# A change to a kernel

A Trainium2 kernel in raw Bass. Each change is traced through the code before it is run; then its result is given, and at the end why.

## The inputs

From the reference program:

~~~python
kernel_name = 'mk_seq_preln_d1_jaxref_r4_a655c6'
~~~

The reference program's inputs, by name, type and shape:

~~~text
L0_attn_x: float32 [4, 512, 512]
L0_attn_Wq: float32 [512, 512]
L0_attn_bq: float32 [512]
L0_attn_Wk: float32 [512, 512]
L0_attn_bk: float32 [512]
L0_attn_Wv: float32 [512, 512]
L0_attn_bv: float32 [512]
L0_attn_Wbeta: float32 [512, 4]
L0_attn_bbeta: float32 [4]
L0_attn_Walpha: float32 [512, 4]
L0_attn_balpha: float32 [4]
L0_ffn_gate_W_packed: int32 [4096, 256]
L0_ffn_gate_scales: float32 [4096, 16]
L0_ffn_up_W_packed: int32 [4096, 256]
L0_ffn_up_scales: float32 [4096, 16]
L0_ffn_down_W_packed: int32 [512, 2048]
L0_ffn_down_scales: float32 [512, 128]
~~~

## The kernel

This version passes the check below. Parts that the changes do not touch are left out, as marked.

~~~python
from contextlib import ExitStack
import concourse.bass as bass
from concourse import mybir
F32 = mybir.dt.float32
F16 = mybir.dt.float16
I32 = mybir.dt.int32
ALU = mybir.AluOpType
ACT = mybir.ActivationFunctionType
NT = 16
NG = 8
NI = NG * 16
XS = 2.0 ** 9
QS = 2.0 ** 10
WS = 2.0 ** 8
IS = 2.0 ** -2
LS = 2.0 ** 8
CODE = WS * 2.0 ** 14
GK = 0.7978845608028654
CUB = 0.044715
class Waits:
    def __init__(self, eng):
        self.eng, self.seen = eng, {}
    def wait_ge(self, sem, value):
        if self.seen.get(sem.name, 0) < value:
            self.eng.wait_ge(sem, value)
            self.seen[sem.name] = value
class Banks:
    def __init__(self, ring):
        self.ring, self.turn, self.freed = ring, 0, {bank: [] for bank in range(8)}
    def take(self, pe, *free):
        bank = self.ring[self.turn % len(self.ring)]
        self.turn += 1
        for sem, value in self.freed[bank]:
            pe.wait_ge(sem, value)
        self.freed[bank] = free
        return bank
KQ = [(kind, h) for h in range(4) for kind in "kq"]
QKV_EARLY = ([(kind, 0, h) for kind in "kq" for h in range(4)] + [("v", 0, h) for h in range(3)]
             + [("k", 1, 0)])
QKV_FIRST = [("k", 1, 2), ("q", 1, 2), ("k", 1, 3), ("q", 1, 3)]
XP = [(0, 0), (1, 0), (0, 1)]
WORDER = {1: 0, 0: 4, 2: 8}
LA, BETA, CD, TD, W2B = 0, 5, 6, 7, 8
GS = 1.0 / (XS * WS)
G0 = 0
def fills(T):
    b, c = T // 4, T % 4
    out = [QKV_FIRST[c]] if b == 0 else []
    if b in (1, 2):
        out += [(kind, b + 1, h) for kind, h in KQ[2 * c:2 * c + 2]]
    if T + 3 < NT:
        out.append(("v", (T + 3) // 4, (T + 3) % 4))
    return out
def nth(i):
    return i + 1 if i < 32 else (i ^ 1) + 1
def on_pool(i):
    return 8 <= i < 15 and i != 11 or 32 <= i < NI - 2
ILO = {}
for _i in sorted(range(NI), key=nth):
    ILO[_i] = 1 + sum(on_pool(j) == on_pool(_i) for j in ILO)
PRODUCT = {name: n + 1 for n, name in enumerate(("P1", "P5", "P7", "P6", "P4", "P3", "P2"))}
COMBINED = {name: n + 1 for n, name in enumerate(("U2", "U3", "odd", "ends", "even"))}
def pair_base(kind, m, each):
    return each * (2 * (m - 16) + (kind == "up"))
def whi_count(k, nib):
    if k < 12:
        return 2 * k + nib + 1
    g, c = k // 6 - 2, k % 6
    return 24 + 10 * g + (1, 2 + nib, 4, 5 + nib, 7 + nib, 9 + nib)[c]
def wlo_count(k, nib):
    if k < 12:
        return 2 * k + nib + 1
    g, c = k // 6 - 2, k % 6
    return 24 + 6 * g + {0: 1, 2: 2, 4: 3 + nib, 5: 5 + nib}[c]
def pair_count(k):
    return 2 * (k // 6 - 2) + k % 6 // 2 + 1
def block_kernel(nc, x, wqkv, bqk, bv, wab, bab, codes, scales, out):
    with ExitStack() as ctx:
        def sb(name, shape, dt):
            return ctx.enter_context(nc.sbuf_tensor(name, shape, dt))
        def sem(name):
            return ctx.enter_context(nc.semaphore(name))
        X1 = sb("X1", [128, NT, 512], F32)
        XT = sb("XT", [128, 2, 4, NT * 128], F16)
        WR0 = sb("WR0", [128, 2, 12, 512], F16)
        WR1 = sb("WR1", [128, 2, 12, 512], F16)
        REG = sb("REG", [128, 2, 2, 2048], F32)
        vv = sb("vv", [128, 4, 512], F32)
        load = sb("load", [128, 4, 512], I32)
        tb = sb("tb", [128, 512], I32)
        wf = sb("wf", [128, 2, 512], F32)
        fw = sb("fw", [128, 2, 512], F32)
# ... lines 93 to 95 left out
        wab_f = sb("wab_f", [128, 4, 8], F32)
        wab_h = sb("wab_h", [128, 2, 4, 8], F16)
        bst = sb("bst", [128, 2, 6], F32)
        mv = sb("mv", [128, 2, 2], F32)
        rs = sb("rs", [128, 2, 2], F32)
        half = sb("half", [128, 4], F32)
        kn_s = sb("kn_s", [128, 2, 5, 4], F32)
        bigA = sb("bigA", [128, 3072], F32)
        bigB = sb("bigB", [128, 2048], F32)
        bigC = sb("bigC", [128, 1024], F32)
        bigD = sb("bigD", [128, 1280], F32)
        def two(ap):
            return ap.rearrange("p (s n) -> p s n", s=2)
        st, xh = two(bigA[:, 0:1024]), two(bigA[:, 1024:2048])
        lau = bigA[:, 2048:3072].bitcast(F16).rearrange("p (s a n) -> p s a n", s=2, a=2)
        dec, att, kwb = two(bigB[:, 0:1024]), bigB[:, 1024:1536], bigB[:, 1536:2048]
        ident, upper, lower, ones = (bigC[:, 128 * j:128 * j + 128] for j in range(4))
        bvb = bigC[:, 512:1024]
        junk = bigD[:, 0:256].bitcast(mybir.dt.bfloat16)
        sm = bigD[:, 256:832].rearrange("p (a n) -> p a n", a=9)
        z = bigD[:, 832:960].rearrange("p (t g) -> p t g", g=8)
        la_h = two(bigD[:, 960:1024].bitcast(F16))
        lau_t, lower_h = bigD[:, 1024:1088], bigD[:, 1088:1152].bitcast(F16)
        WRX = bigA[:, :].bitcast(F16).rearrange("p (g a s k n) -> p g a s k n", g=2, a=2, s=3, k=2)
        R = [two(bigB[:, 512 * j:512 * j + 512]) for j in range(4)]
        GX = [two(bigD[:, 0:512].bitcast(F16)), two(bigD[:, 512:1024].bitcast(F16))]
        GX = [[two(half_set[:, a, :]) for a in range(2)] for half_set in GX]
        GX.append([two(bigB[:, 256:512].bitcast(F16)), two(bigD[:, 1024:1280].bitcast(F16))])
        raw, scl = [load[:, j, :] for j in (0, 2)], [load[:, j, :].bitcast(F32) for j in (1, 3)]
        vals = {"gate": two(load[:, 2:4, :].rearrange("p a n -> p (a n)").bitcast(F32)), "up": two(bigB[:, 1024:2048])}
        def wide(kind, g, a, j):
            if kind == "up":
                return WRX[:, g % 2, a, j]
            return XT[:, a, 0:2, 512 * j + 256:512 * j + 512] if g % 2 else GX[j][a]
        s5b, tS = bigB[:, 0:256], bigB[:, 512:1024]
        wf2 = two(bigC[:, :])
        TB = [REG[:, b % 2, b // 2, :].bitcast(F16).rearrange("p (a t k n) -> p a t k n", a=2, t=4, k=2)
              for b in range(4)]
        WR = [WR0, WR1]
# ... lines 135 to 141 left out
        PS = [ctx.enter_context(nc.psum_tensor(f"ps{i}", [128, 512], F32)) for i in range(8)]
        def h4(ap):
            return ap.rearrange("p (h t) -> p h t", h=4)
        def tiles(ap, odd):
            return ap.rearrange("p k (u e n) -> p k u e n", u=2, e=2)[:, :, :, odd, :]
        def flat4(ap):
            return ap.rearrange("p (k u n) -> p k u n", k=2, u=2)
        def small4(i, T):
            return sm[:, i, 4 * T:4 * T + 4]
        def slot(i):
            n, j = i // 4, i % 4
            return ihl_r[:, j] if n >= 3 and n % 2 else ihl_s[:, j]
        def pair(i):
            return (PS[2], PS[3]) if i < 12 or i % 2 else (PS[4], PS[5])
        def half_bank(kind, name):
            first = 2 if kind == "gate" else 0
            j, o = {"P1": (first, 0), "P5": (first + 1, 0), "P7": (4, 0), "P6": (5, 0), "P4": (first + 1, 0),
                    "P3": (first, 256), "P2": (first, 0)}[name]
            return PS[j][:, o:o + 256]
        def place(k):
            return k % 2 if k < 12 else 0
        def loaded(k):
            return 32 * (k // 2 + 1 if k < 12 else k - 5)
        u16 = tb[:, :].bitcast(F16)
        s_x = [sem(f"s_in{b}") for b in range(7)]
        s_w = [sem(f"s_w{j}") for j in range(3)]
        s_const, s_out = sem("s_const"), sem("s_out")
        s_chunk = [sem(f"s_chunk{k}") for k in range(2)]
        s_setup = sem("s_setup")
        s_stat = {tag: sem(f"s_stat_{tag}") for tag in ("n1", "n2")}
        s_rstd = {tag: sem(f"s_rstd_{tag}") for tag in ("n1", "n2")}
        s_xh = {tag: sem(f"s_xh_{tag}") for tag in ("n1", "n2")}
        s_turn = {tag: sem(f"s_turn_{tag}") for tag in ("n1", "n2")}
        s_hi = {tag: sem(f"s_hi_{tag}") for tag in ("n1", "n2")}
        s_lo = {tag: sem(f"s_lo_{tag}") for tag in ("n1", "n2")}
        s_logit, s_wabh, s_wab, s_wqh, s_wql = (sem(n) for n in ("s_logit", "s_wabh", "s_wab", "s_wqh", "s_wql"))
        s_mm = {kind: sem(f"s_mm_{kind}") for kind in "qkv"}
        s_qkv = {kind: sem(f"s_{kind}") for kind in "qkv"}
        s_gatev, s_gatea, s_gatep, s_cum = (sem(n) for n in ("s_gatev", "s_gatea", "s_gatep", "s_cum"))
        s_lau, s_D, s_dec, s_mask, s_decw = (sem(n) for n in ("s_lau", "s_D", "s_dec", "s_mask", "s_decw"))
        s_kn, s_S, s_ss, s_kscale = (sem(n) for n in ("s_kn", "s_S", "s_ss", "s_kscale"))
        s_kw, s_attn, s_dl, s_yl, s_yg = (sem(n) for n in ("s_kw", "s_attn", "s_dl", "s_yl", "s_yg"))
        s_state, s_yla, s_x1 = (sem(n) for n in ("s_state", "s_yla", "s_x1"))
        s_gu = {kind: sem(f"s_mm_{kind}") for kind in ("gate", "up")}
        s_sq, s_pp, s_tanh, s_wg, s_inter = (sem(n) for n in ("s_sq", "s_pp", "s_tanh", "s_wg", "s_inter"))
        s_gelu = sem("s_gelu")
        s_ihi, s_ilov, s_ilop, s_dn, s_ev = (sem(n) for n in ("s_ihi", "s_ilov", "s_ilop", "s_dn", "s_ev"))
        s_dq, s_whi, s_wlo, s_wl1 = (sem(n) for n in ("s_dq", "s_whi", "s_wlo", "s_wl1"))
        s_chain, s_shi, s_wsum = (sem(n) for n in ("s_chain", "s_shi", "s_wsum"))
        s_R, s_T, s_thi, s_tlo = (sem(n) for n in ("s_R", "s_T", "s_thi", "s_tlo"))
        s_prod, s_snap, s_comb = sem("s_prod"), sem("s_snap"), sem("s_comb")
        def ilo(i):
            return (s_ilop if on_pool(i) else s_ilov), ILO[i]
        def x1(T):
            return (s_x1, 3 * (T // 4) + T % 4) if T % 4 else (s_yla, T + 1)
        bank_of = {}
# ... lines 198 to 200 left out
        def _(eng):
# ... lines 202 to 215 left out
            def logits(T):
                pe.wait_ge(s_hi["n1"], T + 1)
                pe.wait_ge(s_lo["n1"], T + 1)
                pe.wait_ge(s_wab, 1)
                n = 0
                for kt in range(4):
                    for xp, wp in XP:
                        mm = eng.matmul(PS[4][:, 8 * T:8 * T + 8], XT[:, xp, kt, 128 * T:128 * T + 128],
                                        wab_h[:, wp, kt, :], start=(n == 0), stop=(n == 11))
                        n += 1
                mm.then_inc(s_logit, 1)
            def qkv(kind, b, h):
                pe.wait_ge(s_hi["n1"], 4 * b + 4)
                pe.wait_ge(s_lo["n1"], 4 * b + 4)
                j, done = "qkv".index(kind), 4 * b + h + 1
                bank = bank_of[kind, b, h] = banks.take(pe, (s_qkv[kind], done))
                n = 0
                for kt in range(4):
                    pe.wait_ge(s_wqh, WORDER[j] + kt + 1)
                    pe.wait_ge(s_wql, WORDER[j] + kt + 1)
                    for xp, wp in XP:
                        xs = XT[:, xp, kt, 512 * b:512 * b + 512]
                        if kind == "v":
                            lhs, rhs = xs[:, 128 * h:128 * h + 128], wq[:, wp, kt, 1024:1536]
                        else:
                            o = 512 * j + 128 * h
                            lhs, rhs = wq[:, wp, kt, o:o + 128], xs
                        mm = eng.matmul(PS[bank][:, :], lhs, rhs, start=(n == 0), stop=(n == 11))
                        n += 1
                mm.then_inc(s_mm[kind], 1)
            def gates_sum():
                pe.wait_ge(s_gatea, 3)
                pe.wait_ge(s_gatev, 1)
                pe.wait_ge(s_setup, 6)
                for i, m in enumerate((upper, ones, lower)):
                    mm = eng.matmul(PS[4][:, 64 * i:64 * i + 64], m[:, :], sm[:, 0, :], start=True, stop=True)
                mm.then_inc(s_cum, 1)
            def decay(T):
                s = T % 2
                bank = bank_of["dec", T] = banks.take(pe, (s_dec, T + 1))
                pe.wait_ge(s_setup, 7)
                pe.wait_ge(s_lau, T + 1)
                eng.matmul(PS[bank][:, :], lower_h[:, :], lau[:, s, 0, :], start=True, stop=False)
                eng.matmul(PS[bank][:, :], lower_h[:, :], lau[:, s, 1, :], start=False, stop=True).then_inc(s_D, 1)
            def head(T):
                b, c = T // 4, T % 4
                pe.wait_ge(s_qkv["q"], 4 * b + 4)
                pe.wait_ge(s_qkv["k"], 4 * b + 4)
                free = [(s_ss, T + 1)] + ([(s_kw, 3 * b + c + 1)] if c < 3 else [])
                kn = bank_of["kn", T] = banks.take(pe, *free)
                for h in range(4):
                    t = eng.transpose(PS[kn][:, 128 * h:128 * h + 128],
                                      kT[:, b % 2, h, 128 * c:128 * c + 128], ident[:, :])
                t.then_inc(s_kn, 1)
                if T >= 1:
                    pe.wait_ge(s_attn, T)
                else:
                    pe.wait_ge(s_gatea, 6)
                for h in range(4):
                    mm = eng.matmul(PS[4][:, 128 * h:128 * h + 128], kT[:, b % 2, h, 128 * c:128 * c + 128],
                                    qT[:, b % 2, h, 128 * c:128 * c + 128], start=True, stop=True)
                mm.then_inc(s_S, 1)
            def mid(T):
                b, c = T // 4, T % 4
                pe.wait_ge(s_qkv["v"], T + 1)
                if c < 3:
                    dl = bank_of["dl", T] = banks.take(pe, (s_state, 3 * b + c + 1))
                    pe.wait_ge(s_kw, 3 * b + c + 1)
                    for h in range(4):
                        mm = eng.matmul(PS[dl][:, 128 * h:128 * h + 128], kwb[:, 128 * h:128 * h + 128],
                                        vv[:, c, 128 * h:128 * h + 128], start=True, stop=True)
                    mm.then_inc(s_dl, 1)
                yl = bank_of["yl", T] = banks.take(pe, (s_yla, T + 1))
                pe.wait_ge(s_attn, T + 1)
                for h in range(4):
                    mm = eng.matmul(PS[yl][:, 128 * h:128 * h + 128], att[:, 128 * h:128 * h + 128],
                                    vv[:, c, 128 * h:128 * h + 128], start=True, stop=True)
                mm.then_inc(s_yl, 1)
                if c >= 1:
                    yg = bank_of["yg", T] = banks.take(pe, (s_x1, 3 * b + c))
                    pe.wait_ge(s_state, 3 * b + c)
                    for h in range(4):
                        mm = eng.matmul(PS[yg][:, 128 * h:128 * h + 128], qT[:, b % 2, h, 128 * c:128 * c + 128],
                                        st[:, (T - 1) % 2, 128 * h:128 * h + 128], start=True, stop=True)
                    mm.then_inc(s_yg, 1)
            def weights(k, nib):
                pe.wait_ge(s_whi, whi_count(k, nib))
                if k >= 12 and k % 6 in (1, 3):
                    pe.wait_ge(s_wsum, pair_count(k))
                else:
                    pe.wait_ge(s_wlo, wlo_count(k, nib))
            def upgate(i):
# ... lines 308 to 322 left out
                for o, bank, kind in ((0, pg, "gate"), (4, pu, "up")):
# ... lines 324 to 327 left out
                    for kt in range(4):
                        for xp, wp in XP:
                            mm = eng.matmul(bank[:, :], buf[:, wp, o + kt, 128 * j:128 * j + 128],
                                            XT[:, xp, kt, 512 * b:512 * b + 512], start=(n == 0), stop=(n == 11))
                            n += 1
                    mm.then_inc(s_gu[kind], 1)
            def products(kind, m):
                g, b, u = m // 8, m % 8 // 2, m % 2
# ... lines 336 to 348 left out
                def comb(j):
                    return lambda wp, kt: wide(kind, g, wp, j)[:, kt, 128 * u:128 * u + 128]
                def left(k, o):
                    return lambda wp, kt: buf[:, wp, base + k + kt, o:o + 128]
                def toks(k, o):
                    return lambda xp, kt: XT[:, xp, k + kt, t0 + o:t0 + o + 256]
                def sums(t):
                    return lambda xp, kt: TB[b][:, xp, t, kt, :]
                def product(name, w, x):
                    n = 0
                    for kt in range(2):
                        for xp, wp in XP:
                            mm = eng.matmul(half_bank(kind, name), w(wp, kt), x(xp, kt), start=(n == 0), stop=(n == 5))
                            n += 1
                    mm.then_inc(s_prod, 1)
                product("P1", left(0, e0), toks(0, 0))
                product("P5", left(0, o0), sums(0))
# ... lines 366 to 375 left out
            def down(n, tt):
# ... lines 377 to 380 left out
                for j in range(4):
# ... lines 382 to 384 left out
                    for ip, wp in ((0, 0), (0, 1), (1, 0)):
                        mm = eng.matmul(PS[bank][:, :], ih[:, ip, 128 * tt:128 * tt + 128], buf[:, wp, 8 + j, :],
                                        start=(m == 0), stop=(m == 11))
                        m += 1
                mm.then_inc(s_dn, 1)
            for T in range(4):
                turn("n1", T)
            for T in range(4, NT):
                qkv(*QKV_EARLY[T - 4])
                turn("n1", T)
                logits(T - 4)
            qkv("q", 1, 0)
            for T in range(NT - 4, NT):
                logits(T)
            qkv("k", 1, 1)
            gates_sum()
            qkv("q", 1, 1)
            decay(0)
            for T in range(NT):
                i, fill = T - 4, fills(T)
                head(T)
                if T + 1 < NT:
                    decay(T + 1)
                for f in fill[:2]:
                    qkv(*f)
                if not fill:
                    upgate(i)
                if T >= 1:
                    turn("n2", T - 1)
                for f in fill[2:]:
                    qkv(*f)
                if i > 0 and i % 4 == 0:
                    for tt in range(4):
                        down(i // 4 - 1, tt)
                if i >= 0 and fill:
                    upgate(i)
                mid(T)
            for tt in range(3):
# ... lines 423 to 440 left out
        def _(eng):
            ac = Waits(eng)
            def turn(tag, T):
                ac.wait_ge(s_turn[tag], T + 1)
                eng.copy(XT[:, 0, :, 128 * T:128 * T + 128], h4(PS[bank_of[tag, T]][:, :])).then_inc(s_hi[tag], 1)
            def weights_high(j, ks):
                ac.wait_ge(s_w[j], 16)
                for k in ks:
                    eng.mul(wq[:, 0, k, 512 * j:512 * j + 512], wsrc[j][:, k, :], QS).then_inc(s_wqh, 1)
            def project(kind, b, h):
                if kind == "q":
                    ac.wait_ge(s_const, 64)
                    ac.wait_ge(s_mm["q"], 4 * b + h + 1)
                    eng.activation(qT[:, b % 2, h, :], PS[bank_of["q", b, h]][:, :], ACT.Identity,
                                   bias=bqk_s[:, h:h + 1], scale=1.0 / (XS * QS)).then_inc(s_qkv["q"], 1)
            def gates():
                ac.wait_ge(s_gatev, 3)
                eng.activation(sm[:, 0, :], sm[:, 0, :], ACT.Exp).then_inc(s_gatea, 1)
                eng.activation(sm[:, 1, :], sm[:, 1, :], ACT.Exp).then_inc(s_gatea, 1)
                ac.wait_ge(s_gatev, 8)
                eng.activation(sm[:, 0, :], sm[:, 0, :], ACT.Ln).then_inc(s_gatea, 1)
                eng.activation(sm[:, 2, :], sm[:, 2, :], ACT.Ln).then_inc(s_gatea, 1)
                ac.wait_ge(s_gatea, 3)
                eng.mul(la_h[:, 0, :], sm[:, 0, :], LS).then_inc(s_gatea, 1)
                ac.wait_ge(s_cum, 1)
                eng.activation(sm[:, 6:9, :], PS[4][:, 0:192].rearrange("p (a n) -> p a n", a=3),
                               ACT.Exp).then_inc(s_gatea, 1)
            def decay(T):
                ac.wait_ge(s_D, T + 1)
                if T >= 2:
                    ac.wait_ge(s_attn, T - 1)
                eng.activation(dec[:, T % 2, :], PS[bank_of["dec", T]][:, :], ACT.Exp,
                               scale=1.0 / LS).then_inc(s_dec, 1)
            def norms_of_k(T):
                s, kn = T % 2, PS[bank_of["kn", T]]
                ac.wait_ge(s_kn, T + 1)
                if T >= 1:
                    ac.wait_ge(s_ss, T)
                if T >= 2:
                    ac.wait_ge(s_kscale, 4 * (T - 2) + 2)
                for h in range(4):
                    sq = eng.activation(junk[:, 128 * h:128 * h + 128], kn[:, 128 * h:128 * h + 128], ACT.Square,
                                        accum_out=kn_s[:, s, 0, h:h + 1])
                sq.then_inc(s_ss, 1)
            def square(i, pg):
                if i >= 2:
                    ac.wait_ge(*ilo(i - 2))
                eng.activation(fw[:, i % 2, :], pg, ACT.Square, scale=CUB ** 0.5 * GS).then_inc(s_sq, 1)
            def tanh(i):
                w = fw[:, i % 2, :]
                ac.wait_ge(s_pp, nth(i))
                eng.activation(w, w, ACT.Tanh, scale=GK * GS).then_inc(s_tanh, 1)
            def gelu(i, pg):
                if i >= 2:
                    ac.wait_ge(*ilo(i - 2))
                eng.activation(fw[:, i % 2, :], pg, ACT.Gelu_apprx_tanh, scale=GS).then_inc(s_gelu, 1)
            def inter_high(i):
                n = i // 4
                ac.wait_ge(s_inter, nth(i))
                before = n - 1 if n < 3 else (2 if n == 4 else (n - 2 if n > 4 else -1))
                if before >= 0:
                    ac.wait_ge(s_dn, 4 * before + 4)
                if n == 3:
                    ac.wait_ge(s_yl, NT)
                eng.copy(slot(i)[:, 0, :], fw[:, i % 2, :]).then_inc(s_ihi, 1)
            def act_tile(i):
                pg = pair(i)[0][:, :]
                ac.wait_ge(s_gu["gate"], i + 1)
                if i < G0:
                    square(i, pg)
                    tanh(i)
                else:
                    gelu(i, pg)
                inter_high(i)
            def dq_mul(k):
                g, buf = k // 6, WR[k // 6 % 2]
                for nib in range(2):
                    ac.wait_ge(s_dq, 6 * k + 5 + nib)
                    if g == 0:
                        ac.wait_ge(s_wql, 12)
                    if g == 1:
                        ac.wait_ge(s_mm["v"], 16)
                    if g >= 2:
                        ac.wait_ge(s_dn, 16 * (g - 1))
                    eng.copy(buf[:, 0, 2 * (k % 6) + nib, :], wf[:, nib, :]).then_inc(s_whi, 1)
            def dq_first(k):
                base, buf = k % 6 * 2, WR[k // 6 % 2]
                ac.wait_ge(s_dq, 6 * k + 6)
                ac.wait_ge(s_dn, 16 * (k // 6 - 1))
                eng.copy(tiles(buf[:, 0, base:base + 2, :], 0), tiles(wf[:, :, :], 0)).then_inc(s_whi, 1)
            def dq_second(k):
                base, buf = k % 6 * 2, WR[k // 6 % 2]
                for nib in range(2):
                    ac.wait_ge(s_dq, 6 * k + 5 + nib)
                    eng.copy(buf[:, 0, base + nib, :], wf2[:, nib, :]).then_inc(s_whi, 1)
            def dequant(k):
                if k >= 12 and k % 6 < 4:
                    (dq_second if k % 2 else dq_first)(k)
                else:
                    dq_mul(k)
            def dq_sums(k):
                g, base = k // 6, k % 6 // 2 * 4
                kind = "up" if base else "gate"
                a11, a21, a12 = tiles(wf[:, :, :], 0), tiles(wf[:, :, :], 1), tiles(wf2, 0)
                def high(j):
                    return wide(kind, g, 0, j).rearrange("p k (u n) -> p k u n", u=2)
                ac.wait_ge(s_chain, 4 * pair_count(k))
                for src, hi in ((a21, tiles(WR[g % 2][:, 0, base:base + 2, :], 1)), (a11, high(0)),
                                (flat4(tS), high(1)), (a12, high(2))):
                    eng.copy(hi, src).then_inc(s_shi, 1)
            def token_sums(b):
                ac.wait_ge(s_T, 4 * b + 4)
                ac.wait_ge(s_yg, 12)
                for t, q in enumerate((0, 3, 1, 2)):
                    eng.copy(TB[b][:, 0, t], R[q]).then_inc(s_thi, 1)
# ... lines 556 to 640 left out
        def _(eng):
            dv = Waits(eng)
            def stats(tag, T):
                s = T % 2
                if tag == "n1":
                    dv.wait_ge(s_x[(0, 4, 5, 6)[T] if T < 4 else T // 4], 16)
                else:
                    dv.wait_ge(*x1(T))
                eng.bn_stats(bst[:, s, :], X1[:, T, :]).then_inc(s_stat[tag], 1)
                dv.wait_ge(s_stat[tag], 2 * T + 1)
                eng.bn_aggr(mv[:, s, :], bst[:, s, :]).then_inc(s_stat[tag], 1)
            def apply(tag, T):
                s = T % 2
                dv.wait_ge(s_rstd[tag], 2 * T + 2)
                if T >= 2:
                    dv.wait_ge(s_turn[tag], T - 1)
                elif tag == "n2":
                    dv.wait_ge(s_turn["n1"], NT - 1 + T)
                eng.tensor_scalar(xh[:, s, :], X1[:, T, :], mv[:, s, 0:1], rs[:, s, 1:2], ALU.subtract,
                                  ALU.mult).then_inc(s_xh[tag], 1)
            def turn_low(tag, T):
                hi, lo = (XT[:, a, :, 128 * T:128 * T + 128] for a in range(2))
                dv.wait_ge(s_hi[tag], T + 1)
                eng.tensor_tensor(lo, h4(PS[bank_of[tag, T]][:, :]), hi, ALU.subtract).then_inc(s_lo[tag], 1)
            def weights_low(j, ks):
                dv.wait_ge(s_w[j], 16)
                for k in ks:
                    hi, lo = (wq[:, a, k, 512 * j:512 * j + 512] for a in range(2))
                    dv.wait_ge(s_wqh, WORDER[j] + k + 1)
                    eng.scalar_tensor_tensor(lo, wsrc[j][:, k, :], QS, hi, ALU.mult, ALU.subtract).then_inc(s_wql, 1)
            def project(kind, b, h):
                f, done = 1.0 / (XS * QS), 4 * b + h + 1
# ... lines 673 to 679 left out
                elif kind == "k":
                    dv.wait_ge(s_const, 64)
                    dv.wait_ge(s_mm["k"], done)
                    eng.tensor_scalar(kT[:, b % 2, h, :], PS[bank_of["k", b, h]][:, :], f, bqk_s[:, 4 + h:5 + h],
                                      ALU.mult, ALU.add).then_inc(s_qkv["k"], 1)
            def S(i):
                return sm[:, i, :].rearrange("p (t h) -> p t h", h=4)
            def gates():
                za, zb = z[:, :, 0:4], z[:, :, 4:8]
                dv.wait_ge(s_logit, NT)
                eng.scalar_tensor_tensor(
                    z[:, :, :], PS[4][:, 0:128].rearrange("p (t g) -> p t g", g=8), 1.0 / (XS * QS),
                    babb[:, :].unsqueeze(1).broadcast_to([128, NT, 8]), ALU.mult, ALU.add).then_inc(s_gatev, 1)
                dv.wait_ge(s_gatev, 1)
                eng.tensor_scalar(S(0), za, -1.0, 80.0, ALU.mult, ALU.min).then_inc(s_gatev, 1)
                eng.scalar_tensor_tensor(S(1), zb, -1.0, zb, ALU.mult, ALU.min).then_inc(s_gatev, 1)
                dv.wait_ge(s_gatea, 2)
                eng.tensor_scalar(sm[:, 0, :], sm[:, 0, :], 1.0, None, ALU.add).then_inc(s_gatev, 1)
                eng.tensor_scalar(sm[:, 2, :], sm[:, 1, :], 1.0, None, ALU.add).then_inc(s_gatev, 1)
                dv.wait_ge(s_gatev, 5)
                eng.reciprocal(sm[:, 0, :], sm[:, 0, :]).then_inc(s_gatev, 1)
                eng.tensor_scalar(sm[:, 3, :], sm[:, 2, :], -1.0, None, ALU.add).then_inc(s_gatev, 1)
                dv.wait_ge(s_gatev, 7)
                eng.tensor_scalar(sm[:, 0, :], sm[:, 0, :], 1e-6, None, ALU.add).then_inc(s_gatev, 1)
                eng.tensor_scalar(sm[:, 4, :], sm[:, 3, :], 0.0, None, ALU.is_equal).then_inc(s_gatev, 1)
                eng.tensor_scalar(sm[:, 3, :], sm[:, 3, :], 1e-9, None, ALU.max).then_inc(s_gatev, 1)
                dv.wait_ge(s_gatev, 10)
                eng.reciprocal(sm[:, 3, :], sm[:, 3, :]).then_inc(s_gatev, 1)
                dv.wait_ge(s_gatea, 4)
                dv.wait_ge(s_gatev, 11)
                eng.tensor_tensor(sm[:, 2, :], sm[:, 2, :], sm[:, 3, :], ALU.mult).then_inc(s_gatev, 1)
                dv.wait_ge(s_gatev, 12)
                eng.tensor_tensor(sm[:, 2, :], sm[:, 2, :], sm[:, 4, :], ALU.add).then_inc(s_gatev, 1)
                dv.wait_ge(s_gatev, 13)
                eng.tensor_tensor(sm[:, 2, :], sm[:, 2, :], sm[:, 1, :], ALU.mult).then_inc(s_gatev, 1)
                dv.wait_ge(s_gatev, 14)
                eng.scalar_tensor_tensor(S(5), zb, 0.0, S(2), ALU.max, ALU.add).then_inc(s_gatev, 1)
                dv.wait_ge(s_gatea, 6)
                dv.wait_ge(s_gatev, 15)
                eng.tensor_tensor(sm[:, 8, :], sm[:, 8, :], sm[:, 5, :], ALU.mult).then_inc(s_gatev, 1)
            def weigh(T):
                b, c, s = T // 4, T % 4, T % 2
                if c < 3:
                    dv.wait_ge(s_kn, T + 1)
                    dv.wait_ge(s_kscale, 4 * T + 3)
                    dv.wait_ge(s_ss, T + 1)
                    if T >= 1:
                        dv.wait_ge(s_dl, 3 * b + c)
                    eng.tensor_tensor(h4(kwb[:, :]), h4(PS[bank_of["kn", T]][:, :]),
                                      kn_s[:, s, 4, :].unsqueeze(2).broadcast_to([128, 4, 128]),
                                      ALU.mult).then_inc(s_kw, 1)
                dv.wait_ge(s_S, T + 1)
                dv.wait_ge(s_decw, T + 1)
                if T >= 1:
                    dv.wait_ge(s_yl, T)
                eng.tensor_tensor(att[:, :], PS[4][:, :], dec[:, s, :], ALU.mult).then_inc(s_attn, 1)
            def mid(T):
                b, c, s = T // 4, T % 4, T % 2
                if c < 3:
# ... lines 739 to 744 left out
                    else:
# ... lines 746 to 748 left out
                        for h in range(4):
                            hs = slice(128 * h, 128 * h + 128)
                            last = eng.scalar_tensor_tensor(
                                st[:, s, hs], st[:, 1 - s, hs], sm[:, TD, 4 * T + h:4 * T + h + 1], dl[:, hs],
                                ALU.mult, ALU.add)
                        last.then_inc(s_state, 1)
                dv.wait_ge(s_yl, T + 1)
                eng.tensor_tensor(X1[:, T, :], X1[:, T, :], PS[bank_of["yl", T]][:, :], ALU.add).then_inc(s_yla, 1)
                dv.wait_ge(s_yla, T + 1)
                if c >= 1:
                    yg = PS[bank_of["yg", T]]
                    dv.wait_ge(s_yg, 3 * b + c)
                    for h in range(4):
                        hs = slice(128 * h, 128 * h + 128)
                        last = eng.scalar_tensor_tensor(
                            X1[:, T, hs], yg[:, hs], sm[:, CD, 4 * T + h:4 * T + h + 1], X1[:, T, hs],
                            ALU.mult, ALU.add)
                    last.then_inc(s_x1, 1)
                stats("n2", T)
            def gelu_in(i, pg):
                w = fw[:, i % 2, :]
                dv.wait_ge(s_sq, nth(i))
                eng.scalar_tensor_tensor(w, w, 1.0, pg, ALU.add, ALU.mult).then_inc(s_pp, 1)
            def gelu_out(i, pg):
                w = fw[:, i % 2, :]
                dv.wait_ge(s_tanh, nth(i))
                eng.scalar_tensor_tensor(w, w, 1.0, pg, ALU.add, ALU.mult).then_inc(s_wg, 1)
                dv.wait_ge(s_wg, nth(i))
            def inter(i, pu):
                w, f = fw[:, i % 2, :], (0.5 * GS * GS if i < G0 else GS) * IS
                if i >= G0:
                    dv.wait_ge(s_gelu, nth(i) - G0)
                eng.scalar_tensor_tensor(w, w, f, pu, ALU.mult, ALU.mult).then_inc(s_inter, 1)
            def inter_low(i):
                if not on_pool(i):
                    ih = slot(i)
                    dv.wait_ge(s_ihi, nth(i))
                    eng.tensor_tensor(ih[:, 1, :], fw[:, i % 2, :], ih[:, 0, :], ALU.subtract).then_inc(s_ilov, 1)
            def act_tile(i):
                pg, pu = pair(i)
                if i < G0:
                    gelu_in(i, pg[:, :])
                    gelu_out(i, pg[:, :])
                dv.wait_ge(s_gu["up"], i + 1)
                inter(i, pu[:, :])
                inter_low(i)
            def gather(n, tt):
                T = 4 * (n % 4) + tt
                dv.wait_ge(s_dn, 4 * n + tt + 1)
                eng.scalar_tensor_tensor(X1[:, T, :], PS[bank_of["dn", n, tt]][:, :], 1.0 / (WS * IS), X1[:, T, :],
                                         ALU.mult, ALU.add).then_inc(s_ev, 1)
            def dq_bits(k):
                s = place(k)
                dv.wait_ge(s_chunk[s], loaded(k))
                eng.scalar_tensor_tensor(raw[s], raw[s], 12, raw[s], ALU.logical_shift_left,
                                         ALU.bitwise_or).then_inc(s_dq, 1)
                dv.wait_ge(s_dq, 6 * k + 1)
                eng.tensor_scalar(tb[:, :], raw[s], 9, 0x0E000E00, ALU.logical_shift_left,
                                  ALU.bitwise_and).then_inc(s_dq, 1)
                eng.tensor_scalar(raw[s], raw[s], 12, -0x7FFF8000, ALU.logical_shift_left,
                                  ALU.bitwise_and).then_inc(s_dq, 1)
                dv.wait_ge(s_dq, 6 * k + 3)
                eng.tensor_tensor(tb[:, :], tb[:, :], raw[s], ALU.bitwise_or).then_inc(s_dq, 1)
            def dq_finish(k):
# ... lines 813 to 824 left out
                for nib in range(2):
# ... lines 826 to 830 left out
                    eng.scalar_tensor_tensor(dst[:, nib, :], u16[:, nib::2], CODE, scl[s], ALU.mult,
                                             ALU.mult).then_inc(s_dq, 1)
            def token_sums(b):
                dv.wait_ge(s_R, 4 * b + 4)
                for n, (out, x, y) in enumerate(((0, 1, 0), (1, 3, 1), (3, 3, 0), (2, 2, 3))):
                    if n:
                        dv.wait_ge(s_T, 4 * b + n)
                    eng.tensor_tensor(R[out], R[x], R[y], ALU.subtract).then_inc(s_T, 1)
            def combine(kind, m):
                v, at = vals[kind], pair_base(kind, m, 5)
# ... lines 841 to 872 left out
            eng.scalar_tensor_tensor(wab_h[:, 1, :, :], wab_f[:, :, :], QS, wab_h[:, 0, :, :], ALU.mult,
                                     ALU.subtract).then_inc(s_wab, 1)
            stats("n1", 4)
            for T in range(4, NT):
# ... lines 877 to 972 left out
        def _(eng):
            pl = Waits(eng)
            def norm_scale(tag, T):
                s = T % 2
                pl.wait_ge(s_stat[tag], 2 * T + 2)
                eng.tensor_scalar(rs[:, s, 0:1], mv[:, s, 1:2], 1e-5, XS ** -2, ALU.add,
                                  ALU.mult).then_inc(s_rstd[tag], 1)
                pl.wait_ge(s_rstd[tag], 2 * T + 1)
                eng.tensor_tensor(rs[:, s, 1:2], rs[:, s, 0:1], half[:, 0:1], ALU.pow).then_inc(s_rstd[tag], 1)
            def gates():
                pl.wait_ge(s_gatea, 5)
                eng.tensor_scalar(lau_t[:, :], sm[:, 0, :], LS, None, ALU.mult).then_inc(s_gatep, 1)
                pl.wait_ge(s_gatep, 1)
                eng.tensor_tensor(la_h[:, 1, :], lau_t[:, :], la_h[:, 0, :], ALU.subtract).then_inc(s_gatep, 1)
            def decay_rows(T):
                pl.wait_ge(s_gatep, 2)
                pl.wait_ge(s_setup, 5)
                if T >= 2:
                    pl.wait_ge(s_D, T - 1)
                for p in range(2):
                    last = eng.tensor_tensor(
                        h4(lau[:, T % 2, p, :]), upper[:, :].unsqueeze(1).broadcast_to([128, 4, 128]),
                        la_h[:, p, 4 * T:4 * T + 4].unsqueeze(2).broadcast_to([128, 4, 128]), ALU.mult)
                last.then_inc(s_lau, 1)
            def decay_mask(T):
                s = T % 2
                pl.wait_ge(s_dec, T + 1)
                eng.affine_select(out=h4(dec[:, s, :]), in_=h4(dec[:, s, :]), compare_op=ALU.is_ge, fill=0.0,
                                  base=0, pattern=[[0, 4], [1, 128]], channel_multiplier=-1).then_inc(s_mask, 1)
            def head(T):
                b, c, s = T // 4, T % 4, T % 2
                pl.wait_ge(s_ss, T + 1)
                pl.wait_ge(s_gatev, 16)
                if T >= 2 and (T - 2) % 4 < 3:
                    pl.wait_ge(s_kw, 3 * ((T - 2) // 4) + (T - 2) % 4 + 1)
                eng.tensor_scalar(kn_s[:, s, 1, :], kn_s[:, s, 0, :], 1e-24, None, ALU.max).then_inc(s_kscale, 1)
                pl.wait_ge(s_kscale, 4 * T + 1)
                eng.tensor_tensor(kn_s[:, s, 2, :], kn_s[:, s, 1, :], half[:, :], ALU.pow).then_inc(s_kscale, 1)
                pl.wait_ge(s_kscale, 4 * T + 2)
                eng.tensor_tensor(kn_s[:, s, 4, :], kn_s[:, s, 2, :], small4(W2B, T), ALU.mult).then_inc(s_kscale, 1)
                eng.tensor_tensor(kn_s[:, s, 3, :], kn_s[:, s, 2, :], small4(BETA, T), ALU.mult).then_inc(s_kscale, 1)
                if T >= 1:
                    norm_scale("n2", T - 1)
                pl.wait_ge(s_mask, T + 1)
                pl.wait_ge(s_kscale, 4 * T + 4)
                eng.tensor_tensor(h4(dec[:, s, :]), h4(dec[:, s, :]),
                                  kn_s[:, s, 3, :].unsqueeze(2).broadcast_to([128, 4, 128]),
                                  ALU.mult).then_inc(s_decw, 1)
            def inter_low(i):
                if on_pool(i):
                    ih = slot(i)
                    pl.wait_ge(s_ihi, nth(i))
                    eng.tensor_tensor(ih[:, 1, :], fw[:, i % 2, :], ih[:, 0, :], ALU.subtract).then_inc(s_ilop, 1)
            def dequant(k):
                base, buf = k % 6 * 2, WR[k // 6 % 2]
                if k >= 12 and k % 6 in (0, 2):
                    hi, lo = (tiles(buf[:, a, base:base + 2, :], 0) for a in range(2))
                    pl.wait_ge(s_whi, whi_count(k, 0))
                    eng.tensor_tensor(lo, tiles(wf[:, :, :], 0), hi, ALU.subtract).then_inc(s_wlo, 1)
                elif k >= 12 and k % 6 in (1, 3):
                    for nib in range(2):
                        pl.wait_ge(s_whi, whi_count(k, nib))
                        eng.tensor_tensor(buf[:, 1, base + nib, :], wf2[:, nib, :], buf[:, 0, base + nib, :],
                                          ALU.subtract).then_inc(s_wl1, 1)
                else:
                    for nib in range(2):
                        pl.wait_ge(s_whi, whi_count(k, nib))
                        eng.tensor_tensor(buf[:, 1, base + nib, :], wf[:, nib, :], buf[:, 0, base + nib, :],
                                          ALU.subtract).then_inc(s_wlo, 1)
            def dq_chain(k):
                a11, a21, a12, a22 = tiles(wf[:, :, :], 0), tiles(wf[:, :, :], 1), tiles(wf2, 0), tiles(wf2, 1)
# ... lines 1044 to 1046 left out
                pl.wait_ge(s_dq, 6 * k + 6)
                eng.tensor_tensor(flat4(tS), a11, a21, ALU.subtract).then_inc(s_chain, 1)
                pl.wait_ge(s_chain, at + 1)
                eng.tensor_tensor(a21, a21, a22, ALU.add).then_inc(s_chain, 1)
                pl.wait_ge(s_chain, at + 2)
                eng.tensor_tensor(a11, a21, a11, ALU.subtract).then_inc(s_chain, 1)
                pl.wait_ge(s_chain, at + 3)
                pl.wait_ge(s_wl1, 2 * pair_count(k))
                eng.tensor_tensor(a12, a12, a11, ALU.subtract).then_inc(s_chain, 1)
            def dq_sums(k):
                g, base = k // 6, k % 6 // 2 * 4
                kind = "up" if base else "gate"
                a11, a21, a12 = tiles(wf[:, :, :], 0), tiles(wf[:, :, :], 1), tiles(wf2, 0)
                def split(j):
                    return [wide(kind, g, a, j).rearrange("p k (u n) -> p k u n", u=2) for a in range(2)]
                parts = [(a21, [tiles(WR[g % 2][:, a, base:base + 2, :], 1) for a in range(2)]), (a11, split(0)),
                         (flat4(tS), split(1)), (a12, split(2))]
                for j, (src, (hi, lo)) in enumerate(parts):
                    pl.wait_ge(s_shi, 4 * (pair_count(k) - 1) + j + 1)
                    last = eng.tensor_tensor(lo, src, hi, ALU.subtract)
                last.then_inc(s_wsum, 1)
            def token_sums(b):
                quad = [(0, 0), (0, 256), (2, 0), (2, 256)]
                pl.wait_ge(s_hi["n2"], 4 * b + 4)
                pl.wait_ge(s_lo["n2"], 4 * b + 4)
                pl.wait_ge(s_yl, NT)
                pl.wait_ge(s_attn, NT)
                if b:
                    pl.wait_ge(s_tlo, 4 * b)
                for q, (k, o) in enumerate(quad):
                    hi, lo = (XT[:, a, k:k + 2, 512 * b + o:512 * b + o + 256] for a in range(2))
                    eng.tensor_tensor(R[q], hi, lo, ALU.add).then_inc(s_R, 1)
            def token_low(b):
                for t, q in enumerate((0, 3, 1, 2)):
                    pl.wait_ge(s_thi, 4 * b + t + 1)
                    eng.tensor_tensor(TB[b][:, 1, t], R[q], TB[b][:, 0, t], ALU.subtract).then_inc(s_tlo, 1)
            eng.memset(ident[:, :], 0.0).then_inc(s_setup, 1)
            eng.memset(ones[:, :], 1.0).then_inc(s_setup, 1)
# ... lines 1085 to 1092 left out
            pl.wait_ge(s_setup, 6)
            eng.tensor_scalar(lower_h[:, :], lower[:, :], 1.0, None, ALU.mult).then_inc(s_setup, 1)
            for T in range(NT):
                norm_scale("n1", T)
# ... lines 1097 to 1142 left out
        def _(eng):
            sp = Waits(eng)
            xv = x.rearrange("(b i p) d -> b p i d", b=4, p=128)
            wv = wqkv.rearrange("(k p) n -> k p n", p=128)
            ov = out.rearrange("(t p) d -> t p d", p=128)
            def load_x(b):
                eng.dma_start(X1[:, 4 * b:4 * b + 4, :], xv[b]).then_inc(s_x[b], 16)
            def load_w(j):
                eng.dma_start(wsrc[j], wv[:, :, 512 * j:512 * j + 512].rearrange("k p n -> p k n")).then_inc(s_w[j], 16)
            def load_chunk(k):
                s = place(k)
                if k >= 2:
                    sp.wait_ge(s_dq, 6 * (k - 2 if k <= 12 else k - 1) + 6)
                eng.dma_start(raw[s], codes[k // 6, k % 6]).then_inc(s_chunk[s], 16)
                src = scales[k // 6, k % 6]
                rep = bass.AP(src.tensor, src.offset, [[512, 8], [0, 16], [1, 512]])
                eng.dma_start(scl[s], rep).then_inc(s_chunk[s], 16)
            for T in range(4):
                eng.dma_start(X1[:, T, :], xv[0, :, T, :]).then_inc(s_x[(0, 4, 5, 6)[T]], 16)
            load_w(1)
            eng.dma_start(wab_f[:, :, :], wab.rearrange("(k p) n -> p k n", p=128)).then_inc(s_const, 16)
            eng.dma_start(bqk_s[:, :], bqk).then_inc(s_const, 16)
            eng.dma_start(bvb[:, :], bv.broadcast_to([128, 512])).then_inc(s_const, 16)
            eng.dma_start(babb[:, :], bab.broadcast_to([128, 8])).then_inc(s_const, 16)
            load_x(1)
            load_w(0)
            load_w(2)
            load_x(2)
            load_x(3)
            for k in range(48):
                load_chunk(k)
            for T in range(NT):
                sp.wait_ge(s_ev, 4 * (NI // 4 - 4) + T + 1)
                eng.dma_start(ov[T], X1[:, T, :]).then_inc(s_out, 16)
            sp.wait_ge(s_out, 16 * NT)
def kernel(**inputs):
    import numpy as np
    import concourse.bacc as bacc
    from concourse.bass_utils import run_bass_kernel_spmd as run
    a = {k[3:]: np.asarray(v) for k, v in inputs.items()}
    n = np.arange(4096).reshape(16, 128, 2).transpose(0, 2, 1).reshape(-1)
    def gu_codes(w):
        return w[n].T.reshape(2, 128, 8, 512).transpose(2, 0, 1, 3)
    def gu_scales(w):
        return w[n].T.reshape(2, 8, 8, 512).transpose(2, 0, 1, 3)
    codes = np.concatenate([gu_codes(a["ffn_gate_W_packed"]), gu_codes(a["ffn_up_W_packed"]),
                            a["ffn_down_W_packed"].T.reshape(8, 2, 128, 512)], axis=1)
    scales = np.concatenate([gu_scales(a["ffn_gate_scales"]), gu_scales(a["ffn_up_scales"]),
                             a["ffn_down_scales"].T.reshape(8, 2, 8, 512)], axis=1)
    arrays = {
        "x": a["attn_x"].reshape(2048, 512),
        "wqkv": np.concatenate([a["attn_Wq"], a["attn_Wk"], a["attn_Wv"]], axis=1),
        "bqk": np.concatenate([a["attn_bq"].reshape(4, 128), a["attn_bk"].reshape(4, 128)]).T,
        "bv": a["attn_bv"].reshape(1, 512),
        "wab": np.concatenate([a["attn_Walpha"], a["attn_Wbeta"]], axis=1),
        "bab": np.concatenate([a["attn_balpha"], a["attn_bbeta"]]).reshape(1, 8),
        "codes": codes,
        "scales": scales,
    }
    arrays = {k: np.ascontiguousarray(v) for k, v in arrays.items()}
    nc = bacc.Bacc("TRN2", target_bir_lowering=False, num_devices=1)
    args = [nc.dram_tensor(k, v.shape, mybir.dt.from_np(v.dtype), kind="ExternalInput").ap() for k, v in arrays.items()]
    out = nc.dram_tensor("y", (2048, 512), F32, kind="ExternalOutput").ap()
    block_kernel(nc, *args, out)
    r = run(nc, [arrays], core_ids=[0])
    return r.results[0]["y"].reshape(4, 512, 512)
~~~

## The check

Each version is built for the chip and then run in the instruction-level simulator with its race detector on. The run must end, and the outputs must be finite and agree with the reference within bounds. A version can fail by a data race, a semaphore race, a deadlock, NaN or inf, wrong values, a read of memory that it has not written, or a refusal by the build. The simulator fills memory that was never written with NaN and refuses most reads of bytes that still belong to an earlier tile. The race detector takes semaphore waits and drains, with what follows from them, as order. Queue order serves between TensorE's matmuls and transposes, except in the row-tile case below; on another engine it does not order a compute instruction's write after an earlier compute instruction's read, whatever the distance. It also counts as data races, when nothing orders them, two engines on one PSUM bank and 32-partition quadrant, reads included; two matmuls from different row tiles of one tiling mode into one bank and quadrant; and two Pool instructions in which different Q7 cores both read or both write the same 16 partitions, the cores being counted from each operand's start partition. A wait on an engine's compute instruction covers its earlier compute instructions. Most reads of SBUF or PSUM bytes last written under another tensor's name are refused, padding included.

## Change 1, to the kernel above

~~~diff
--- before.py
+++ after.py
@@ -74,7 +74,7 @@
     return 24 + 6 * g + {0: 1, 2: 2, 4: 3 + nib, 5: 5 + nib}[c]
 def pair_count(k):
     return 2 * (k // 6 - 2) + k % 6 // 2 + 1
-def block_kernel(nc, x, wqkv, bqk, bv, wab, bab, codes, scales, out):
+def block_kernel(nc, x, wqkv, bqk, bv, wab, bab, codes, scales, out, cla):
     with ExitStack() as ctx:
         def sb(name, shape, dt):
             return ctx.enter_context(nc.sbuf_tensor(name, shape, dt))
@@ -108,6 +108,7 @@
             return ap.rearrange("p (s n) -> p s n", s=2)
         st, xh = two(bigA[:, 0:1024]), two(bigA[:, 1024:2048])
         lau = bigA[:, 2048:3072].bitcast(F16).rearrange("p (s a n) -> p s a n", s=2, a=2)
+        rows, cla_t = two(bigA[:, 2048:3072]), fw[0:64, 0, 0:128]
         dec, att, kwb = two(bigB[:, 0:1024]), bigB[:, 1024:1536], bigB[:, 1536:2048]
         ident, upper, lower, ones = (bigC[:, 128 * j:128 * j + 128] for j in range(4))
         bvb = bigC[:, 512:1024]
@@ -178,6 +179,8 @@
         s_mm = {kind: sem(f"s_mm_{kind}") for kind in "qkv"}
         s_qkv = {kind: sem(f"s_{kind}") for kind in "qkv"}
         s_gatev, s_gatea, s_gatep, s_cum = (sem(n) for n in ("s_gatev", "s_gatea", "s_gatep", "s_cum"))
+        s_cla, s_clout = sem("s_cla"), sem("s_clout")
+        s_rows = [sem(f"s_rows{s}") for s in range(2)]
         s_lau, s_D, s_dec, s_mask, s_decw = (sem(n) for n in ("s_lau", "s_D", "s_dec", "s_mask", "s_decw"))
         s_kn, s_S, s_ss, s_kscale = (sem(n) for n in ("s_kn", "s_S", "s_ss", "s_kscale"))
         s_kw, s_attn, s_dl, s_yl, s_yg = (sem(n) for n in ("s_kw", "s_attn", "s_dl", "s_yl", "s_yg"))
@@ -249,6 +252,7 @@
                 pe.wait_ge(s_setup, 6)
                 for i, m in enumerate((upper, ones, lower)):
                     mm = eng.matmul(PS[4][:, 64 * i:64 * i + 64], m[:, :], sm[:, 0, :], start=True, stop=True)
+                mm = eng.matmul(PS[4][0:64, 192:320], sm[:, 0, :], upper[:, :], start=True, stop=True)
                 mm.then_inc(s_cum, 1)
             def decay(T):
                 s = T % 2
@@ -271,6 +275,7 @@
                     pe.wait_ge(s_attn, T)
                 else:
                     pe.wait_ge(s_gatea, 6)
+                    pe.wait_ge(s_cla, 2)
                 for h in range(4):
                     mm = eng.matmul(PS[4][:, 128 * h:128 * h + 128], kT[:, b % 2, h, 128 * c:128 * c + 128],
                                     qT[:, b % 2, h, 128 * c:128 * c + 128], start=True, stop=True)
@@ -403,8 +408,8 @@
             for T in range(NT):
                 i, fill = T - 4, fills(T)
                 head(T)
-                if T + 1 < NT:
-                    decay(T + 1)
+                if T == 0:
+                    decay(1)
                 for f in fill[:2]:
                     qkv(*f)
                 if not fill:
@@ -466,11 +471,14 @@
                 eng.activation(sm[:, 6:9, :], PS[4][:, 0:192].rearrange("p (a n) -> p a n", a=3),
                                ACT.Exp).then_inc(s_gatea, 1)
             def decay(T):
-                ac.wait_ge(s_D, T + 1)
-                if T >= 2:
+                if T < 2:
+                    ac.wait_ge(s_D, T + 1)
+                    eng.activation(dec[:, T % 2, :], PS[bank_of["dec", T]][:, :], ACT.Exp,
+                                   scale=1.0 / LS).then_inc(s_dec, 1)
+                else:
+                    ac.wait_ge(s_lau, T + 1)
                     ac.wait_ge(s_attn, T - 1)
-                eng.activation(dec[:, T % 2, :], PS[bank_of["dec", T]][:, :], ACT.Exp,
-                               scale=1.0 / LS).then_inc(s_dec, 1)
+                    eng.activation(dec[:, T % 2, :], rows[:, T % 2, :], ACT.Exp).then_inc(s_dec, 1)
             def norms_of_k(T):
                 s, kn = T % 2, PS[bank_of["kn", T]]
                 ac.wait_ge(s_kn, T + 1)
@@ -715,6 +723,8 @@
                 dv.wait_ge(s_gatev, 14)
                 eng.scalar_tensor_tensor(S(5), zb, 0.0, S(2), ALU.max, ALU.add).then_inc(s_gatev, 1)
                 dv.wait_ge(s_gatea, 6)
+                eng.tensor_copy(cla_t, PS[4][0:64, 192:320]).then_inc(s_cla, 1)
+                eng.tensor_copy(sm[:, 1, :], PS[4][:, 0:64]).then_inc(s_cla, 1)
                 dv.wait_ge(s_gatev, 15)
                 eng.tensor_tensor(sm[:, 8, :], sm[:, 8, :], sm[:, 5, :], ALU.mult).then_inc(s_gatev, 1)
             def weigh(T):
@@ -987,13 +997,18 @@
             def decay_rows(T):
                 pl.wait_ge(s_gatep, 2)
                 pl.wait_ge(s_setup, 5)
-                if T >= 2:
-                    pl.wait_ge(s_D, T - 1)
-                for p in range(2):
-                    last = eng.tensor_tensor(
-                        h4(lau[:, T % 2, p, :]), upper[:, :].unsqueeze(1).broadcast_to([128, 4, 128]),
-                        la_h[:, p, 4 * T:4 * T + 4].unsqueeze(2).broadcast_to([128, 4, 128]), ALU.mult)
-                last.then_inc(s_lau, 1)
+                if T < 2:
+                    for p in range(2):
+                        last = eng.tensor_tensor(
+                            h4(lau[:, T, p, :]), upper[:, :].unsqueeze(1).broadcast_to([128, 4, 128]),
+                            la_h[:, p, 4 * T:4 * T + 4].unsqueeze(2).broadcast_to([128, 4, 128]), ALU.mult)
+                    last.then_inc(s_lau, 1)
+                else:
+                    row = h4(rows[:, T % 2, :])
+                    pl.wait_ge(s_rows[T % 2], 16 * (T // 2))
+                    pl.wait_ge(s_cla, 2)
+                    eng.tensor_tensor(row, row, small4(1, T).unsqueeze(2).broadcast_to([128, 4, 128]),
+                                      ALU.subtract).then_inc(s_lau, 1)
             def decay_mask(T):
                 s = T % 2
                 pl.wait_ge(s_dec, T + 1)
@@ -1157,6 +1172,13 @@
                 src = scales[k // 6, k % 6]
                 rep = bass.AP(src.tensor, src.offset, [[512, 8], [0, 16], [1, 512]])
                 eng.dma_start(scl[s], rep).then_inc(s_chunk[s], 16)
+            def load_rows(T):
+                if T >= 4:
+                    sp.wait_ge(s_dec, T - 1)
+                else:
+                    sp.wait_ge(s_D, T - 1)
+                eng.dma_start(rows[:, T % 2, :], cla[512 * T:512 * T + 512].unsqueeze(0).broadcast_to([128, 512])
+                              ).then_inc(s_rows[T % 2], 16)
             for T in range(4):
                 eng.dma_start(X1[:, T, :], xv[0, :, T, :]).then_inc(s_x[(0, 4, 5, 6)[T]], 16)
             load_w(1)
@@ -1169,7 +1191,21 @@
             load_w(2)
             load_x(2)
             load_x(3)
-            for k in range(48):
+            load_chunk(0)
+            load_chunk(1)
+            sp.wait_ge(s_cla, 1)
+            eng.dma_start(cla.rearrange("(r c) -> r c", c=128), cla_t).then_inc(s_clout, 16)
+            sp.wait_ge(s_clout, 16)
+            load_rows(2)
+            load_rows(3)
+            k = 2
+            for T in range(NT):
+                if 4 <= T + 3 < NT:
+                    load_rows(T + 3)
+                if T in (0, 1, 2, 3, 5, 7):
+                    load_chunk(k)
+                    k += 1
+            for k in range(8, 48):
                 load_chunk(k)
             for T in range(NT):
                 sp.wait_ge(s_ev, 4 * (NI // 4 - 4) + T + 1)
@@ -1203,6 +1239,7 @@
     nc = bacc.Bacc("TRN2", target_bir_lowering=False, num_devices=1)
     args = [nc.dram_tensor(k, v.shape, mybir.dt.from_np(v.dtype), kind="ExternalInput").ap() for k, v in arrays.items()]
     out = nc.dram_tensor("y", (2048, 512), F32, kind="ExternalOutput").ap()
-    block_kernel(nc, *args, out)
+    cla = nc.dram_tensor("cla", (8192,), F32).ap()
+    block_kernel(nc, *args, out, cla)
     r = run(nc, [arrays], core_ids=[0])
     return r.results[0]["y"].reshape(4, 512, 512)
~~~

### Trace

1. The diff, hunk by hunk.
- `block_kernel` gains `cla`, a DRAM tensor of 8192 floats.
- `rows` is bigA[:, 2048:3072] as two F32 slots of 512, the same bytes as `lau`. `cla_t` is fw[0:64, 0, 0:128].
- New semaphores: `s_cla`, `s_clout`, `s_rows[0..1]`.
- `gates_sum`: a fourth matmul into PS[4][0:64, 192:320].
- PE `head(0)` waits `s_cla` 2. PE `decay` runs only for T = 0 and 1.
- ACT `decay(T>=2)` reads `rows` after `s_lau`.
- DVE `gates`: two PSUM copies, to `cla_t` and to sm[:, 1, :].
- Pool `decay_rows(T>=2)`: subtract in place on `rows`.
- SP: `load_rows`, the store to `cla`, and chunk loads reordered. Host: `cla` declared.

2. Shapes and mathematics. The stationary operand sm[:, 0, :] is [128, 64], the moving operand `upper` is [128, 128], so the output is [64, 128] on partitions 0 to 63, columns 192 to 319 of one bank. Output row r = 4T+h holds the sum over p of la[p, r]·upper[p, c]: the inclusive cumulative sum at c, given that `upper` also serves as the mask multiplied into `lau`. The first cumulative matmul gives cum[t, r] = sum over p of upper[p, t]·la[p, r]. So rows − sm[:,1] = cum[c] − cum[partition]. The old form was sum over p of lower_h[p, i]·upper[p, t]·la[p]. With `lower` strict (p > i), that is the sum over i < p <= t, equal to cum[t] − cum[i]. `lower` is built in left-out lines; in `gates_sum` lower.T @ la gives the suffix sum, which serves as W2B, consistent with the strict form. The scale LS is correctly dropped at T >= 2.

3. Is exponentiation safe above the mask? For t < i the old value was 0, exp 1. Now cum[t] − cum[i] is positive there, up to the sum of |la| over 127 tokens. la = ln(sigmoid + 1e-6); za is drawn from inputs, and −za is capped at 80, so the floor is ln(1e-6) = −13.8 per token. With typical gates near sigmoid(0), la is about −0.7 to −0.8, and 127 of them give about 90 to 100. exp(88.7) overflows fp32. So does an inf appear? `decay_mask` then does affine_select with fill 0, which replaces t < i, so an inf would not reach `dec` after masking. But "inf on the way" counts. The magnitude depends on the bias `attn_balpha`, which is not printed. If it were 0, |la| averages ln 2 plus a variance term: about 0.7 to 0.8, and the corner entry i = 127, t = 0 sums 127 of them, 89 to 102. This stands as a serious question: the exponent for T >= 2 has no clamp in `eng.activation(dec[:, T % 2, :], rows[:, T % 2, :], ACT.Exp)`.

4. Does the PSUM group survive? Each matmul in `gates_sum` has start=True, single, in PS[4]; first_mm clears bits and not data, so earlier columns stay. Columns 0 to 191 also hold logits 0 to 127, which DVE reads in `gates` before `s_gatea` 3, so order holds transitively: s_gatev 1 is waited by PE. The sm[:, 0] operand is ready by s_gatea 3; `upper` by s_setup 6.

5. DVE reads of PS[4] against ACT. `dv.wait_ge(s_gatea, 6)`: the sixth ACT increment is the Exp of columns 0 to 191, itself after s_cum 1. ACT increments are Exp, Exp, Ln, Ln, mul, Exp = 6. So both copies follow ACT's bank read. PE `head(0)` overwrites PS[4] after s_cla 2, which covers both copies. Bank clash closed.

6. sm[:, 1, :] overwritten: readers are ACT Exp writing it, `sm[:,2] = sm[:,1]+1` (gatev 5), and the multiply by sm[:, 1] that makes gatev 14. DVE writes it after gatea 6; the preceding wait in code is `dv.wait_ge(s_gatev, 14)` ahead of S(5). Gatev 14 counts: z 1, two 3, two 5, two 7, three 10, recip 11, 12, 13, 14. The multiply reading sm[:,1] is the 14th, so the write after read is ordered. S(5) reads zb and S(2) only. ACT's own use of sm[:, 1] was gatea 2. Does another row alias 1? LA, BETA, CD, TD, W2B are 0, 5, 6, 7, 8. No.

7. `cla_t` in fw: does anything else use fw[0:64, 0, 0:128] early? `fw` is written by ACT gelu(0) in `act_tile(0)`, at T=4. Its write needs order after the SP store's read. The store reads `cla_t`; SP waits s_clout 16, then `load_rows`; Pool waits s_rows 16, s_lau 3, ACT decay(2) waits s_lau 3, all before act_tile(0) if decay(2) precedes it on ACT, and gate 0 comes at T=4. Order established. Whether `wsrc` uses `fw` lies in left-out lines 135 to 141. Copy to `cla_t` follows s_gatea 6, after all first q/k/v matmuls for b=0 only; weights are all converted by then for "v" block 0, waited by wqh and wql up to 12 before PE's gates_sum. So even that aliasing is ordered.

8. `rows` against `lau`. Slot s of `rows` covers bigA columns 2048+512s to +511, and lau slot s (two F16 halves of 512) covers the same 512 words. load_rows(2): SP waits s_D 1, decay(0)'s matmuls read lau slot 0. load_rows(3): s_D 2. s_D only reaches 2 in total, and no left-over user: ACT uses s_D for T < 2, Pool's wait is removed. load_rows(4): s_dec 3, decay(2) read slot 0. Last: load_rows(15): s_dec 14, i.e. decay(13). Each ACT decay increments s_dec once. s_rows counts: T=2 16, T=4 32, T=14 16·7=112; 16·(T//2) matches: T=2 gives 16, T=14 112. Slot 1 T=3 16, T=15 112. One DMA in flight per slot semaphore, since the next waits dec after Pool's wait.

9. SP queue deadlock? Before: load_chunk(k) waits s_dq. Now at T=0 load_rows(3) is skipped (4 <= 3 false), chunk 2 waits dq 6. T=1: load_rows(4) waits s_dec 3, then chunk 3 (dq 12). T=2: rows 5, chunk 4 waits dq 18; T=3: rows 6 waits dec 5, chunk 5 dq 24; T=5 chunk 6 after rows 8 (dec 7); T=7 chunk 7 after rows 10 (dec 9). Rows 11 to 15 then need no chunk. Is chunk needed by upgate earlier than its dec? upgate(0) at T=4 uses gate and up chunks; group 0 chunks 0 to 3, issued by dec 4. Down chunks 4, 5 after dec 6; down(0) at T=8. Chunks 6, 7 belong to group 1. The DVE dequantisation schedule is in left-out lines, so its match with (0,1,2,3,5,7) is not visible; the pattern looks cut to it.

10. Could bank turns shift? `banks.take` is called by PE for fewer decays; order of takes stays Python order and freed lists travel with banks, so only the schedule changes. bank_of["dec", T] for T >= 2 is not read. WRX aliases bigA later, after T loop; dec 16 precedes `s_yl` NT.

11. DRAM store: [64, 128] to cla in r-major; row block T begins at 512T = 4T·128, matching heads. The s_clout 16 wait orders the read. The broadcast DMA source is legal, slowest dim 128.

12. Weighing. Ordering and counts close. The remaining fault candidate is step 3: the exponent, unclamped, above the diagonal. The Trainium skill gives exp a finite saturation only for special inputs and leaves overflow to the table, so exp of above 88.7 would be inf in fp32. The affine select hides it from the output, since it selects and does not multiply. The gate distribution is unseen, but the default bias-free gate gives about 90 to 100 at the corner in each of 14 tiles and 4 heads, and a decay bias could reduce it. The forecast leans on an inf in `dec` on the way, with a pass as the alternative should the select absorb it or the gates be mild; the riskiest new access otherwise is load_rows over `lau`, closed by `sp.wait_ge(s_D, T - 1)`.

Verdict before the run: it produces NaN or inf (chance of passing: 50 in 100).

### Result

The version passed the check. It also gave the right result on a Trainium2 chip.

## Why change 1 passed

A near version failed with a data race:

~~~text
PsumBankConflict: PSUM bank conflict (core 0): DVE READ(ps4) and the earlier Activation READ(ps4) both use PSUM bank 4, partitions 0-31, and nothing orders them: the earlier instruction is Activation instruction #39 and engine DVE is only synchronized with Activation instructions through #37.
Prior Instruction I-8561 : ACT Activation wait:S[s_cum]>=1 out=[dt.float32@bigD_set+640:[[1280, 128], [1, 192]]] in=[dt.float32@ps4_set:[[512, 128], [1, 192]], 0, 1, 0] func=ActivationFunctionType.Exp  update:S[s_gatea]++1
Current Instruction I-10379 : DVE TensorCopy wait:S[s_cum]>=1 out=[dt.float32@fw_set:[[1024, 64], [1, 128]]] in=[dt.float32@ps4_set+192:[[512, 64], [1, 128]]]  update:S[s_cla]++1
~~~

From that version to this one:

~~~diff
--- before.py
+++ after.py
@@ -723,8 +723,7 @@
                 dv.wait_ge(s_gatev, 14)
                 eng.scalar_tensor_tensor(S(5), zb, 0.0, S(2), ALU.max, ALU.add).then_inc(s_gatev, 1)
-                dv.wait_ge(s_cum, 1)
+                dv.wait_ge(s_gatea, 6)
                 eng.tensor_copy(cla_t, PS[4][0:64, 192:320]).then_inc(s_cla, 1)
                 eng.tensor_copy(sm[:, 1, :], PS[4][:, 0:64]).then_inc(s_cla, 1)
-                dv.wait_ge(s_gatea, 6)
                 dv.wait_ge(s_gatev, 15)
                 eng.tensor_tensor(sm[:, 8, :], sm[:, 8, :], sm[:, 5, :], ALU.mult).then_inc(s_gatev, 1)
~~~

The easiest place to break is the pair of new DVE reads of `PS[4]`. ACT's sixth gate instruction, the `Exp` into `sm[:, 6:9, :]`, reads columns 0 to 191 of that bank on all 128 partitions. The copy to `cla_t` reads columns 192 to 319 on partitions 0 to 63: other columns, but the same bank and quadrants.

In the near version both engines were released by `s_cum` 1. Its message names the `cla_t` copy (I-10379) against that `Exp` (I-8561), ACT #39, with DVE synchronised only through #37. This fits DVE's earlier `dv.wait_ge(s_gatea, 4)`: the fourth increment is the second `Ln`, then come the `mul` and the `Exp`. The later `dv.wait_ge(s_gatea, 6)` stood below both copies, too late.

Here `dv.wait_ge(s_gatea, 6)` stands above both. It implies `s_cum` as well, because ACT waited `s_cum` 1 before the `Exp`, and the increment sits on the fourth matmul. `head(0)` then waits `s_cla` 2 before PE rewrites the bank.

The rule that decides is in the check and on the Trainium skill's PSUM page: two engines on one bank and quadrant collide, two reads and disjoint columns included. The near version on a chip: not run.

The trace in hindsight. Step 3 went wrong, and step 12 forecast from it. It assumed a zero `attn_balpha` and gates near sigmoid(0), giving "about 90 to 100", though no gate data is printed; whether any entry passed 88.7 is not shown by the run.

The printed code also shows where such an entry would go. `decay_mask` waits `s_dec`, and its `affine_select` with `fill=0.0` keeps only t >= partition. Pool's multiply waits `s_mask`, and DVE's product waits `s_decw`, so no arithmetic meets the unmasked part. In the kept part, t >= partition, the exponent sums logs of sigmoid plus 1e-6, hence is essentially not positive. Step 12 saw that the select hides the value from the output and chose NaN or inf. Step 12 also misstates the Trainium skill's ScalarE pages: the special result for +Inf is +Inf, and it is inputs past the high threshold that get a saturation cubic, so inf above 88.7 does not follow from them.

Step 9 also slips: chunks 4 and 5 follow the `s_dec` 4 and 5 waits of rows 5 and 6, not "after dec 6". Step 7's "for b=0 only" is wrong: PE issues k(1,0), q(1,0) and k(1,1) before `gates_sum`, and v(0,3) later. Step 5 closed the real bank risk correctly.

To carry over. When a change adds a read of a PSUM bank that another engine also reads, check for a wait on that engine's instruction, not only on the matmul. When a change leaves only the mask after an Exp, check that the exponent stays below overflow in the masked part too, and that the mask selects and comes before any arithmetic on the result.
